# First version of a fused gated attention and top-1 expert block, with hand-written semaphores across five engines

A Trainium2 kernel in raw Bass, reviewed for correctness before it was run.

## The reference

~~~python
import numpy as np
import jax
import jax.numpy as jnp
def _softmax(x, axis=-1):
    return jax.nn.softmax(x, axis=axis)
def _gelu(x):
    return jax.nn.gelu(x, approximate=True)
def _silu(x):
    return jax.nn.silu(x)
def _sigmoid(x):
    return jax.nn.sigmoid(x)
def _layernorm(x, axis=-1, eps=1e-05):
    m = jnp.mean(x, axis=axis, keepdims=True)
    v = jnp.var(x, axis=axis, keepdims=True)
    return (x - m) / jnp.sqrt(v + eps)
def _scatter_add(tgt, idx, src, axis=0):
    return tgt.at[idx].add(src)
def _segment_sum(src, seg, n):
    return jax.ops.segment_sum(src, seg, n)
kernel_name = 'mk_flamingo_gated_d1_seqx_r8_bcef39'
def setup_inputs(seed: int=0):
    np.random.seed(seed)
    _w = jnp.asarray
    def _rec_inputs():
        import jax
        import jax.numpy as jnp
        _rk = jax.random.key(seed)
        x = 0.0001212 + 1 * jax.random.normal(jax.random.fold_in(_rk, 1), (8, 128, 128), jnp.float32)
        _lenS = 128 - jax.random.randint(jax.random.fold_in(_rk, 7), (8,), 0, max(1, 128 // 4) + 1, jnp.int32)
        _lenS2 = 128 - jax.random.randint(jax.random.fold_in(_rk, 8), (8,), 0, max(1, 128 // 4) + 1, jnp.int32)
        _ctx_1024P = jax.random.normal(jax.random.fold_in(_rk, 11), (8, 16, 128), jnp.float32)
        _ctx_1024c = jax.random.dirichlet(jax.random.fold_in(_rk, 511), 0.3 * jnp.ones((16,), jnp.float32), (8, 128))
        _ctx_1024t = jnp.einsum('bsk,bkd->bsd', _ctx_1024c, _ctx_1024P)
        _ctx_1024t = _ctx_1024t * jax.lax.rsqrt(jnp.mean(jnp.square(_ctx_1024t)) + 1e-12) * 0.953939
        ctx_1024 = -0.000125008 + 0.999885 * (_ctx_1024t + 0.3 * jax.random.normal(jax.random.fold_in(_rk, 611), (8, 128, 128), jnp.float32))
        _g = jax.random.normal(jax.random.fold_in(_rk, 9001), (2, 1), jnp.float32)
        _g = jnp.sign(_g) * jnp.maximum(jnp.abs(_g), 1.0) + (_g == 0) * 1.0
        g_xattn = _g[0]
        g_ffn = _g[1]
        return (x, ctx_1024, g_xattn, g_ffn)
    x, ctx_1024, g_xattn, g_ffn = _rec_inputs()
    def _L0_xattn_setup():
        import jax, jax.numpy as jnp
        import numpy as np
        B, L, D_MODEL, N_HEADS = (4, 1024, 128, 16)
        D_DEPTH = D_MODEL // N_HEADS
        def _split_heads(x):
            b, l, _ = x.shape
            return x.reshape(b, l, N_HEADS, D_DEPTH).transpose(0, 2, 1, 3)
        def _combine_heads(x):
            b, _, l, _ = x.shape
            return x.transpose(0, 2, 1, 3).reshape(b, l, D_MODEL)
        key = jax.random.key(seed)
        ks = jax.random.split(key, 8)
        s = 1.0 / np.sqrt(D_MODEL)
        return {'v': jax.random.normal(ks[0], (B, L, D_MODEL), dtype=jnp.float32), 'k': jax.random.normal(ks[1], (B, L, D_MODEL), dtype=jnp.float32), 'q': jax.random.normal(ks[2], (B, L, D_MODEL), dtype=jnp.float32), 'wq_w': jax.random.normal(ks[3], (D_MODEL, D_MODEL), dtype=jnp.float32) * s, 'wq_b': jnp.zeros((D_MODEL,), jnp.float32), 'wk_w': jax.random.normal(ks[4], (D_MODEL, D_MODEL), dtype=jnp.float32) * s, 'wk_b': jnp.zeros((D_MODEL,), jnp.float32), 'wv_w': jax.random.normal(ks[5], (D_MODEL, D_MODEL), dtype=jnp.float32) * s, 'wv_b': jnp.zeros((D_MODEL,), jnp.float32), 'wc_w': jax.random.normal(ks[6], (D_MODEL, D_MODEL), dtype=jnp.float32) * s, 'wc_b': jnp.zeros((D_MODEL,), jnp.float32)}
    _L0_xattn_all = _L0_xattn_setup()
    _L0_xattn_in = {k: v for k, v in _L0_xattn_all.items() if k in ('wq_w', 'wq_b', 'wk_w', 'wk_b', 'wv_w', 'wv_b', 'wc_w', 'wc_b')}
    del _L0_xattn_all
    def _L0_ffn_setup():
        import jax, jax.numpy as jnp
        import numpy as np
        B, S, D, E, F = (2, 256, 128, 8, 512)
        key = jax.random.key(seed)
        ks = jax.random.split(key, 4)
        return {'hidden_states': jax.random.normal(ks[0], (B, S, D), dtype=jnp.float32), 'Wr': jax.random.normal(ks[1], (D, E), dtype=jnp.float32) * (1.0 / np.sqrt(D)), 'W1': jax.random.normal(ks[2], (E, D, F), dtype=jnp.float32) * (1.0 / np.sqrt(D)), 'b1': jnp.zeros((E, F), dtype=jnp.float32), 'W2': jax.random.normal(ks[3], (E, F, D), dtype=jnp.float32) * (1.0 / np.sqrt(F)), 'b2': jnp.zeros((E, D), dtype=jnp.float32)}
    _L0_ffn_all = _L0_ffn_setup()
    _L0_ffn_in = {k: v for k, v in _L0_ffn_all.items() if k in ('Wr', 'W1', 'b1', 'W2', 'b2')}
    del _L0_ffn_all
    return {'x': x, 'ctx_1024': ctx_1024, 'g_xattn': g_xattn, 'g_ffn': g_ffn, 'L0_xattn_wq_w': _L0_xattn_in['wq_w'], 'L0_xattn_wq_b': _L0_xattn_in['wq_b'], 'L0_xattn_wk_w': _L0_xattn_in['wk_w'], 'L0_xattn_wk_b': _L0_xattn_in['wk_b'], 'L0_xattn_wv_w': _L0_xattn_in['wv_w'], 'L0_xattn_wv_b': _L0_xattn_in['wv_b'], 'L0_xattn_wc_w': _L0_xattn_in['wc_w'], 'L0_xattn_wc_b': _L0_xattn_in['wc_b'], 'L0_ffn_Wr': _L0_ffn_in['Wr'], 'L0_ffn_W1': _L0_ffn_in['W1'], 'L0_ffn_b1': _L0_ffn_in['b1'], 'L0_ffn_W2': _L0_ffn_in['W2'], 'L0_ffn_b2': _L0_ffn_in['b2']}
def reference(x, ctx_1024, g_xattn, g_ffn, L0_xattn_wq_w, L0_xattn_wq_b, L0_xattn_wk_w, L0_xattn_wk_b, L0_xattn_wv_w, L0_xattn_wv_b, L0_xattn_wc_w, L0_xattn_wc_b, L0_ffn_Wr, L0_ffn_W1, L0_ffn_b1, L0_ffn_W2, L0_ffn_b2):
    import jax
    import jax.numpy as jnp
    def _L0_xattn_ref(v, k, q, wq_w, wq_b, wk_w, wk_b, wv_w, wv_b, wc_w, wc_b):
        import jax, jax.numpy as jnp
        import numpy as np
        B, L, D_MODEL, N_HEADS = (4, 1024, 128, 16)
        D_DEPTH = D_MODEL // N_HEADS
        def _split_heads(x):
            b, l, _ = x.shape
            return x.reshape(b, l, N_HEADS, D_DEPTH).transpose(0, 2, 1, 3)
        def _combine_heads(x):
            b, _, l, _ = x.shape
            return x.transpose(0, 2, 1, 3).reshape(b, l, D_MODEL)
        q_heads = jax.nn.elu(_split_heads(q @ wq_w + wq_b)) + 1.0
        k_heads = jax.nn.elu(_split_heads(k @ wk_w + wk_b)) + 1.0
        v_heads = _split_heads(v @ wv_w + wv_b)
        k_cumsum = jnp.cumsum(k_heads, axis=1)
        attn_free = q_heads * (k_heads / k_cumsum) * v_heads
        return _combine_heads(attn_free) @ wc_w + wc_b
    def _L0_ffn_ref(hidden_states, Wr, W1, b1, W2, b2):
        import jax, jax.numpy as jnp
        import numpy as np
        B, S, D, E, F = (2, 256, 128, 8, 512)
        b, s, d = hidden_states.shape
        e = Wr.shape[1]
        x = hidden_states.reshape(b * s, d)
        router_logits = x @ Wr
        router_probs = jax.nn.softmax(router_logits, axis=-1)
        expert_idx = jnp.argmax(router_probs, axis=-1)
        p_max = jnp.max(router_probs, axis=-1, keepdims=True)
        def expert_mlp(w1, bb1, w2, bb2):
            h = jax.nn.gelu(x @ w1 + bb1, approximate=False)
            return h @ w2 + bb2
        outs = jax.vmap(expert_mlp)(W1, b1, W2, b2)
        onehot = jax.nn.one_hot(expert_idx, e, dtype=x.dtype)
        next_states = jnp.einsum('te,etd->td', onehot, outs)
        out = p_max * next_states
        return out.reshape(b, s, d)
    x = x + jnp.tanh(g_xattn[0]) * _L0_xattn_ref(ctx_1024, ctx_1024, _layernorm(x, axis=-1), L0_xattn_wq_w, L0_xattn_wq_b, L0_xattn_wk_w, L0_xattn_wk_b, L0_xattn_wv_w, L0_xattn_wv_b, L0_xattn_wc_w, L0_xattn_wc_b)
    x = x + jnp.tanh(g_ffn[0]) * _L0_ffn_ref(_layernorm(x, axis=-1), L0_ffn_Wr, L0_ffn_W1, L0_ffn_b1, L0_ffn_W2, L0_ffn_b2)
    return x
_drawn_inputs = setup_inputs
def setup_inputs(seed=0):
    import zlib
    import numpy as np
    out = dict(_drawn_inputs(seed))
    spreads = {'L0_xattn_wq_b': (0.0, 0.27),
     'L0_xattn_wk_b': (0.0, 0.34),
     'L0_xattn_wv_b': (0.0, 0.1),
     'L0_xattn_wc_b': (0.0, 0.1),
     'L0_ffn_b1': (0.0, 0.345),
     'L0_ffn_b2': (0.0, 0.1)}
    factors = {}
    for name, (base, spread) in spreads.items():
        noise = np.random.default_rng([zlib.crc32(name.encode()), seed]).standard_normal(out[name].shape)
        drawn = base * np.exp(spread * noise) if base else spread * noise
        out[name] = jnp.asarray(drawn.astype(out[name].dtype))
    for name, factor in factors.items():
        out[name] = (out[name] * factor).astype(out[name].dtype)
    return out
~~~

## The kernel

A first version; none has passed the check yet.

The kernel computes the whole block in one launch: layernorm, the element-wise attention with its cumulative sum over heads, the gated residual, a second layernorm, routing, and the expert MLP. Tokens are processed in two halves of 512 so that the engines overlap, each half with four PSUM banks. The head cumulative sum is one matmul against a 0/1 mask, and the reciprocal, share and product steps are split between the vector and Pool engines. Routed tokens are scattered to DRAM in 15 padded blocks of 128, and each block runs only its own expert, with W1 double-buffered by a register-indexed load.

~~~python
from contextlib import ExitStack
import concourse.bass as bass
from concourse import mybir
ALU = mybir.AluOpType
ACT = mybir.ActivationFunctionType
F32 = mybir.dt.float32
BF16 = mybir.dt.bfloat16
I32 = mybir.dt.int32
U32 = mybir.dt.uint32
AX_X = mybir.AxisListType.X
P = 128
HEADS = 16
EPS = 1e-5
NO_TOKEN = 65535
def gated_block_kernel(nc, x, ctx, g_xattn, g_ffn, wq, bq, wk, bk, wv, bv, wc, bc, wr, w1, b1, w2, b2, out):
    B, S, D = x.shape
    E, _, F = w1.shape
    T = B * S
    NT = T // P
    NH = 2
    TH = NT // NH
    W = TH * P
    FC = F // P
    BLOCKS = (T + E * (P - 1)) // P
    GROUPS = [(0, 4), (4, 8), (8, 12), (12, BLOCKS)]
    MU, RS, GATE, ID, ROW = D, D + 1, D + 2, D + 3, D + 4
    NB = F + D
    assert S == P and D == P and W == 512 and F == 512 and BLOCKS == 15 and E == 8
    x_rows = x.rearrange("b p d -> p b d")
    ctx_rows = ctx.rearrange("b p d -> p b d")
    out_rows = out.rearrange("b p d -> (b p) d")
    slots = nc.dram_tensor("slots", (BLOCKS * P, ROW), F32).ap()
    with ExitStack() as stack:
        def sb(name, shape, dt=F32):
            return stack.enter_context(nc.sbuf_tensor(name, shape, dt))
        def sem(name):
            return stack.enter_context(nc.semaphore(name))
        x_sb = sb("x_sb", [P, NT, D])
        c_sb = sb("c_sb", [P, NT, D])
        wq_sb, wk_sb, wv_sb, wc_sb = (sb(n, [P, D]) for n in ("wq_sb", "wk_sb", "wv_sb", "wc_sb"))
        wr_sb = sb("wr_sb", [P, E])
        bq_sb, bk_sb, bv_sb = (sb(n, [P, 1]) for n in ("bq_sb", "bk_sb", "bv_sb"))
        bc_sb = sb("bc_sb", [P, D])
        g_sb = sb("g_sb", [P, 2])
        be_sb = sb("be_sb", [E, NB])
        w2_sb = sb("w2_sb", [P, E, FC, D])
        diff = sb("diff", [P, P])
        ident = sb("ident", [P, P])
        diff_i = sb("diff_i", [P, P], I32)
        depth_diff = sb("depth_diff", [P, P], I32)
        same_depth = sb("same_depth", [P, P])
        minus_half = sb("minus_half", [P, TH])
        head_sum = sb("head_sum", [P, P])
        before = sb("before", [P, P], BF16)
        ones = sb("ones", [P, P], BF16)
        rev = sb("rev", [P, E])
        ediff = sb("ediff", [P, E, E])
        earlier = sb("earlier", [P, E, E])
        first_slot = sb("first_slot", [1, BLOCKS])
        no_rows = sb("no_rows", [P, BLOCKS * ROW], U32)
        stats = sb("stats", [P, NT, 6])
        mv = sb("mv", [P, NT, 2])
        xn = sb("xn", [P, NT, D])
        tg = sb("tg", [P, 2])
        xb = sb("xb", [P, NT, D])
        cT, xnT, kexp, krelu, qexp, qrelu, kf, qf, inv, share, qk, attn = (
            sb(n, [P, T]) for n in ("cT", "xnT", "kexp", "krelu", "qexp", "qrelu", "kf", "qf", "inv", "share", "qk", "attn"))
        rows = sb("rows", [P, NT, ROW])
        stats2 = sb("stats2", [P, NT, 6])
        xn2 = sb("xn2", [P, NT, D])
        xn2T = sb("xn2T", [P, T])
        logit = sb("logit", [P, NT, E])
        top = sb("top", [P, NT])
        below = sb("below", [P, NT, E])
        expo = sb("expo", [P, NT, E])
        total = sb("total", [P, NT])
        pmax = sb("pmax", [P, NT])
        hit = sb("hit", [P, NT, E])
        score = sb("score", [P, NT, E])
        best = sb("best", [P, NT])
        onehot = sb("onehot", [P, NT, E], BF16)
        padded = sb("padded", [P, E], I32)
        room = sb("room", [P, E], I32)
        eprod = sb("eprod", [P, E, E])
        base = sb("base", [P, E])
        stop_of = sb("stop_of", [1, E])
        passed = sb("passed", [1, BLOCKS, E])
        eb_f = sb("eb_f", [1, BLOCKS])
        eb = sb("eb", [1, BLOCKS], I32)
        place = sb("place", [P, NT, E])
        placed = sb("placed", [P, NT, E])
        pos_f = sb("pos_f", [P, NT])
        pos = sb("pos", [P, NT], I32)
        b_hi, b_mid, b_lo = (sb(n, [E, NB], BF16) for n in ("b_hi", "b_mid", "b_lo"))
        b_r1 = sb("b_r1", [E, NB])
        b_r2 = sb("b_r2", [E, NB])
        b_parts = sb("b_parts", [3, E, NB], BF16)
        slot_rows = sb("slot_rows", [P, BLOCKS, ROW])
        sx = sb("sx", [P, BLOCKS, D])
        sxT = sb("sxT", [P, BLOCKS, P])
        w1_sb = sb("w1_sb", [P, 2, F])
        hid = sb("hid", [P, 2, FC, P])
        res = sb("res", [P, BLOCKS, D])
        ps = [stack.enter_context(nc.psum_tensor(f"ps{i}", [P, 512], F32)) for i in range(8)]
        x_in = [sem(f"x_in{h}") for h in range(NH)]
        c_in = [sem(f"c_in{h}") for h in range(NH)]
        wk_in, wq_in, wv_in, g_in, bc_in, wc_in, wr_in, be_in, bparts_in, w2_in = (
            sem(n) for n in ("wk_in", "wq_in", "wv_in", "g_in", "bc_in", "wc_in", "wr_in", "be_in", "bparts_in", "w2_in"))
        slots_cleared, slots_written = sem("slots_cleared"), sem("slots_written")
        rows_in = [sem(f"rows_in{g}") for g in range(len(GROUPS))]
        w1_in = [sem("w1_in0"), sem("w1_in1")]
        stored = sem("stored")
        diff_made, ident_made, masks_made, ones_made, norow_made, ids_made, iotas_made = (
            sem(n) for n in ("diff_made", "ident_made", "masks_made", "ones_made", "norow_made", "ids_made", "iotas_made"))
        half_made, eps_done, eps2_done = sem("half_made"), sem("eps_done"), sem("eps2_done")
        inv_done = sem("inv_done")
        depth_made, earlier_made = sem("depth_made"), sem("earlier_made")
        (st_done, mv_done, rstd_done, xn_done, cT_ps, cT_done, xnT_ps, xnT_done, k_ps, q_ps, v_ps, sum_ps,
         k_act, q_act, kf_done, qf_done, share_done, qk_done, attn_done, tg_done, xb_done, y_ps, x1_done) = (
            sem(n) for n in ("st_done", "mv_done", "rstd_done", "xn_done", "cT_ps", "cT_done", "xnT_ps", "xnT_done",
                             "k_ps", "q_ps", "v_ps", "sum_ps", "k_act", "q_act", "kf_done", "qf_done",
                             "share_done", "qk_done", "attn_done", "tg_done", "xb_done", "y_ps", "x1_done"))
        (st2_done, mv2_done, rstd2_done, xn2_done, xn2T_ps, xn2T_done, logit_ps, logit_done, top_done, below_done,
         expo_done, total_done, pmax_done, gate_done, hit_done, score_done, best_done, onehot_done, count_ps,
         route_step, eb_done, place_done, pos_done) = (
            sem(n) for n in ("st2_done", "mv2_done", "rstd2_done", "xn2_done", "xn2T_ps", "xn2T_done", "logit_ps",
                             "logit_done", "top_done", "below_done", "expo_done", "total_done", "pmax_done",
                             "gate_done", "hit_done", "score_done", "best_done", "onehot_done", "count_ps",
                             "route_step", "eb_done", "place_done", "pos_done"))
        bsplit, sx_done, sxT_ps, sxT_done, h_ps, hid_done, e_ps, res_done = (
            sem(n) for n in ("bsplit", "sx_done", "sxT_ps", "sxT_done", "h_ps", "hid_done", "e_ps", "res_done"))
        block = stack.enter_context(nc.Block())
        @block.sync
        def _(sp):
            for h in range(NH):
                t = slice(h * TH, (h + 1) * TH)
                sp.dma_start(x_sb[:, t, :], x_rows[:, t, :]).then_inc(x_in[h], 16)
                sp.dma_start(c_sb[:, t, :], ctx_rows[:, t, :]).then_inc(c_in[h], 16)
            sp.dma_start(wc_sb[:], wc).then_inc(wc_in, 16)
            sp.dma_start(wr_sb[:], wr).then_inc(wr_in, 16)
            sp.wait_ge(norow_made, 1)
            sp.dma_start(slots.rearrange("(p b) r -> p (b r)", p=P),
                         no_rows[:].bitcast(F32)).then_inc(slots_cleared, 16)
            sp.wait_ge(bsplit, 5)
            for j, part in enumerate((b_hi, b_mid, b_lo)):
                sp.dma_start(b_parts[j:j + 1, :, :], part[:]).then_inc(bparts_in, 16)
            sp.dma_start(w2_sb[:], w2.rearrange("e (c p) d -> p e c d", p=P)).then_inc(w2_in, 16)
            sp.wait_ge(slots_written, 16 * NT)
            for g, (a, z) in enumerate(GROUPS):
                sp.dma_start(slot_rows[:, a:z, :],
                             slots[a * P:z * P, :].rearrange("(b p) r -> p b r", p=P)).then_inc(rows_in[g], 16)
            def load_w1(b, u):
                e = sp.value_load(eb[0:1, bass.ds(b, 1)], min_val=0, max_val=E - 1)
                sp.dma_start(w1_sb[:, u, :], w1[bass.ds(e, 1), :, :].rearrange("o d f -> d (o f)")).then_inc(w1_in[u], 16)
            sp.wait_ge(eb_done, 1)
            load_w1(0, 0)
            load_w1(1, 1)
            with sp.Fori(1, BLOCKS // 2) as i:
                for u in range(2):
                    sp.wait_ge(h_ps, 2 * i + u - 1)
                    load_w1(2 * i + u, u)
            sp.wait_ge(h_ps, BLOCKS - 2)
            load_w1(BLOCKS - 1, 0)
        @block.gpsimd
        def _(pool):
            pool.iota(diff[:], [[1, P]], base=P, channel_multiplier=-1,
                      allow_small_or_imprecise_dtypes=True).then_inc(diff_made, 1)
            pool.memset(minus_half[:], -0.5).then_inc(half_made, 1)
            pool.memset(no_rows[:], NO_TOKEN).then_inc(norow_made, 1)
            pool.memset(ones[:], 1.0).then_inc(ones_made, 1)
            pool.iota(rows[:, :, ID].bitcast(I32), [[P, NT]], base=0, channel_multiplier=1).then_inc(ids_made, 1)
            pool.iota(rev[:], [[-1, E]], base=E, channel_multiplier=0,
                      allow_small_or_imprecise_dtypes=True).then_inc(iotas_made, 1)
            pool.iota(ediff[:], [[1, E], [-1, E]], base=0, channel_multiplier=0,
                      allow_small_or_imprecise_dtypes=True).then_inc(iotas_made, 1)
            pool.iota(first_slot[:], [[P, BLOCKS]], base=0, channel_multiplier=0,
                      allow_small_or_imprecise_dtypes=True).then_inc(iotas_made, 1)
            def rstd(h, var, var_done, eps_done, done):
                pool.wait_ge(var_done, (h + 1) * TH)
                pool.tensor_scalar(var, var, EPS, None, ALU.add).then_inc(eps_done, 1)
                pool.wait_ge(eps_done, h + 1)
                pool.tensor_tensor(var, var, minus_half[:], ALU.pow).then_inc(done, 1)
            pool.wait_ge(half_made, 1)
            for h in range(NH):
                rstd(h, mv[:, h * TH:(h + 1) * TH, 1], mv_done, eps_done, rstd_done)
            for h in range(NH):
                s = slice(h * W, (h + 1) * W)
                pool.wait_ge(inv_done, h + 1)
                pool.wait_ge(kf_done, h + 1)
                pool.tensor_tensor(share[:, s], kf[:, s], inv[:, s], ALU.mult).then_inc(share_done, 1)
                pool.wait_ge(qf_done, h + 1)
                pool.wait_ge(share_done, h + 1)
                pool.tensor_tensor(qk[:, s], qf[:, s], share[:, s], ALU.mult).then_inc(qk_done, 1)
            for h in range(NH):
                rstd(h, rows[:, h * TH:(h + 1) * TH, RS], mv2_done, eps2_done, rstd2_done)
            pool.wait_ge(slots_cleared, 16)
            pool.wait_ge(ids_made, 1)
            pool.wait_ge(gate_done, 1)
            pool.wait_ge(pos_done, 1)
            for t in range(NT):
                pool.indirect_dma_start(
                    out=slots, out_offset=bass.IndirectOffsetOnAxis(ap=pos[:, t:t + 1].bitcast(U32), axis=0),
                    in_=rows[:, t, :], in_offset=None).then_inc(slots_written, 16)
            for b in range(BLOCKS):
                pool.wait_ge(res_done, b + 1)
                pool.indirect_dma_start(
                    out=out_rows,
                    out_offset=bass.IndirectOffsetOnAxis(ap=slot_rows[:, b, ID:ID + 1].bitcast(U32), axis=0),
                    in_=res[:, b, :], in_offset=None, bounds_check=T - 1, oob_is_err=False).then_inc(stored, 16)
            pool.wait_ge(stored, 16 * BLOCKS)
        @block.scalar
        def _(act):
            act.dma_start(wk_sb[:], wk).then_inc(wk_in, 16)
            act.dma_start(bk_sb[:], bk.rearrange("(d o) -> d o", o=1)).then_inc(wk_in, 16)
            act.dma_start(wq_sb[:], wq).then_inc(wq_in, 16)
            act.dma_start(bq_sb[:], bq.rearrange("(d o) -> d o", o=1)).then_inc(wq_in, 16)
            act.dma_start(wv_sb[:], wv).then_inc(wv_in, 16)
            act.dma_start(bv_sb[:], bv.rearrange("(d o) -> d o", o=1)).then_inc(wv_in, 16)
            act.dma_start(g_sb[:, 0:1], g_xattn.partition_broadcast(P)).then_inc(g_in, 16)
            act.dma_start(g_sb[:, 1:2], g_ffn.partition_broadcast(P)).then_inc(g_in, 16)
            act.dma_start(bc_sb[:], bc.partition_broadcast(P)).then_inc(bc_in, 16)
            act.dma_start(be_sb[:, 0:F], b1).then_inc(be_in, 16)
            act.dma_start(be_sb[:, F:NB], b2).then_inc(be_in, 16)
            act.wait_ge(g_in, 32)
            act.activation(tg[:], g_sb[:], ACT.Tanh).then_inc(tg_done, 1)
            for h in range(NH):
                s = slice(h * W, (h + 1) * W)
                act.wait_ge(cT_ps, h + 1)
                act.activation(cT[:, s], ps[4 * h][:], ACT.Copy).then_inc(cT_done, 1)
                act.wait_ge(k_ps, h + 1)
                act.wait_ge(wk_in, 32)
                act.activation(kexp[:, s], ps[4 * h + 2][:], ACT.Exp, bias=bk_sb[:]).then_inc(k_act, 1)
                act.activation(krelu[:, s], ps[4 * h + 2][:], ACT.Relu, bias=bk_sb[:]).then_inc(k_act, 1)
                act.wait_ge(q_ps, h + 1)
                act.wait_ge(wq_in, 32)
                act.activation(qexp[:, s], ps[4 * h + 3][:], ACT.Exp, bias=bq_sb[:]).then_inc(q_act, 1)
                act.activation(qrelu[:, s], ps[4 * h + 3][:], ACT.Relu, bias=bq_sb[:]).then_inc(q_act, 1)
            for h in range(NH):
                s = slice(h * W, (h + 1) * W)
                act.wait_ge(xn2T_ps, h + 1)
                act.activation(xn2T[:, s], ps[4 * h + 3][:], ACT.Copy).then_inc(xn2T_done, 1)
            act.wait_ge(below_done, 1)
            act.activation(expo[:], below[:], ACT.Exp).then_inc(expo_done, 1)
            for g, (a, z) in enumerate(GROUPS):
                act.wait_ge(sxT_ps, g + 1)
                act.activation(sxT[:, a:z, :], ps[4 + g][:, 0:(z - a) * P].rearrange("p (b s) -> p b s", s=P),
                               ACT.Copy).then_inc(sxT_done, 1)
            def gelu(b, u):
                act.wait_ge(h_ps, b + 1)
                act.activation(hid[:, u, :, :], ps[u][:].rearrange("p (c s) -> p c s", c=FC),
                               ACT.Gelu).then_inc(hid_done, 1)
            gelu(0, 0)
            gelu(1, 1)
            with act.Fori(1, BLOCKS // 2) as i:
                for u in range(2):
                    act.wait_ge(e_ps, 2 * i + u - 1)
                    gelu(2 * i + u, u)
            act.wait_ge(e_ps, BLOCKS - 2)
            gelu(BLOCKS - 1, 0)
        @block.vector
        def _(dve):
            dve.wait_ge(diff_made, 1)
            dve.tensor_scalar(ident[:], diff[:], float(P), None, ALU.is_equal).then_inc(ident_made, 1)
            dve.tensor_copy(diff_i[:], diff[:]).then_inc(depth_made, 1)
            dve.wait_ge(depth_made, 1)
            dve.tensor_scalar(depth_diff[:], diff_i[:], D // HEADS - 1, None, ALU.bitwise_and).then_inc(depth_made, 1)
            dve.wait_ge(depth_made, 2)
            dve.tensor_scalar(same_depth[:], depth_diff[:], 0.0, None, ALU.is_equal).then_inc(depth_made, 1)
            dve.tensor_scalar(before[:], diff[:], float(P), None, ALU.is_gt).then_inc(masks_made, 1)
            for h in range(NH):
                dve.wait_ge(x_in[h], 16)
                for t in range(h * TH, (h + 1) * TH):
                    dve.bn_stats(stats[:, t, :], x_sb[:, t, :]).then_inc(st_done, 1)
                for t in range(h * TH, (h + 1) * TH):
                    dve.wait_ge(st_done, t + 1)
                    dve.bn_aggr(mv[:, t, :], stats[:, t, :]).then_inc(mv_done, 1)
                ts = slice(h * TH, (h + 1) * TH)
                dve.wait_ge(rstd_done, h + 1)
                for t in range(h * TH, (h + 1) * TH):
                    last = dve.tensor_scalar(xn[:, t, :], x_sb[:, t, :], mv[:, t, 0:1], mv[:, t, 1:2],
                                             ALU.subtract, ALU.mult)
                last.then_inc(xn_done, 1)
            dve.wait_ge(depth_made, 3)
            dve.scalar_tensor_tensor(head_sum[:], diff[:], float(P), same_depth[:], ALU.is_ge, ALU.mult).then_inc(masks_made, 1)
            dve.wait_ge(tg_done, 1)
            dve.wait_ge(bc_in, 16)
            for h in range(NH):
                ts = slice(h * TH, (h + 1) * TH)
                s = slice(h * W, (h + 1) * W)
                A, Bk, C = ps[4 * h], ps[4 * h + 1], ps[4 * h + 2]
                dve.wait_ge(xnT_ps, h + 1)
                dve.tensor_copy(xnT[:, s], Bk[:]).then_inc(xnT_done, 1)
                dve.scalar_tensor_tensor(xb[:, ts, :], bc_sb[:].unsqueeze(1).broadcast_to([P, TH, D]), tg[:, 0:1],
                                         x_sb[:, ts, :], ALU.mult, ALU.add).then_inc(xb_done, 1)
                dve.wait_ge(k_act, 2 * h + 2)
                dve.scalar_tensor_tensor(kf[:, s], kexp[:, s], 1.0, krelu[:, s], ALU.min, ALU.add).then_inc(kf_done, 1)
                dve.wait_ge(q_act, 2 * h + 2)
                dve.scalar_tensor_tensor(qf[:, s], qexp[:, s], 1.0, qrelu[:, s], ALU.min, ALU.add).then_inc(qf_done, 1)
                dve.wait_ge(sum_ps, h + 1)
                dve.reciprocal(inv[:, s], Bk[:]).then_inc(inv_done, 1)
            dve.wait_ge(wv_in, 32)
            for h in range(NH):
                ts = slice(h * TH, (h + 1) * TH)
                s = slice(h * W, (h + 1) * W)
                A, Bk, C = ps[4 * h], ps[4 * h + 1], ps[4 * h + 2]
                dve.wait_ge(v_ps, h + 1)
                dve.wait_ge(qk_done, h + 1)
                dve.scalar_tensor_tensor(attn[:, s], A[:], bv_sb[:], qk[:, s], ALU.add, ALU.mult).then_inc(attn_done, 1)
            for h in range(NH):
                ts = slice(h * TH, (h + 1) * TH)
                C = ps[4 * h + 2]
                dve.wait_ge(y_ps, h + 1)
                dve.wait_ge(xb_done, h + 1)
                dve.scalar_tensor_tensor(rows[:, ts, 0:D], C[:].rearrange("p (t d) -> p t d", d=D), tg[:, 0:1],
                                         xb[:, ts, :], ALU.mult, ALU.add).then_inc(x1_done, 1)
                dve.wait_ge(x1_done, h + 1)
                for t in range(h * TH, (h + 1) * TH):
                    dve.bn_stats(stats2[:, t, :], rows[:, t, 0:D]).then_inc(st2_done, 1)
                for t in range(h * TH, (h + 1) * TH):
                    dve.wait_ge(st2_done, t + 1)
                    dve.bn_aggr(rows[:, t, MU:MU + 2], stats2[:, t, :]).then_inc(mv2_done, 1)
                dve.wait_ge(rstd2_done, h + 1)
                for t in range(h * TH, (h + 1) * TH):
                    last = dve.tensor_scalar(xn2[:, t, :], rows[:, t, 0:D], rows[:, t, MU:MU + 1], rows[:, t, RS:RS + 1],
                                             ALU.subtract, ALU.mult)
                last.then_inc(xn2_done, 1)
            dve.wait_ge(be_in, 32)
            dve.tensor_copy(b_hi[:], be_sb[:]).then_inc(bsplit, 1)
            dve.wait_ge(bsplit, 1)
            dve.tensor_tensor(b_r1[:], be_sb[:], b_hi[:], ALU.subtract).then_inc(bsplit, 1)
            dve.wait_ge(bsplit, 2)
            dve.tensor_copy(b_mid[:], b_r1[:]).then_inc(bsplit, 1)
            dve.wait_ge(bsplit, 3)
            dve.tensor_tensor(b_r2[:], b_r1[:], b_mid[:], ALU.subtract).then_inc(bsplit, 1)
            dve.wait_ge(bsplit, 4)
            dve.tensor_copy(b_lo[:], b_r2[:]).then_inc(bsplit, 1)
            dve.wait_ge(iotas_made, 3)
            dve.tensor_scalar(earlier[:], ediff[:], 0.0, None, ALU.is_gt).then_inc(earlier_made, 1)
            te = [P, NT, E]
            for h in range(NH):
                dve.wait_ge(logit_ps, h + 1)
                dve.tensor_copy(logit[:, h * TH:(h + 1) * TH, :],
                                ps[4 * h][:, 0:TH * E].rearrange("p (t e) -> p t e", e=E)).then_inc(logit_done, 1)
            dve.wait_ge(logit_done, NH)
            dve.reduce_max(top[:], logit[:], AX_X).then_inc(top_done, 1)
            dve.wait_ge(top_done, 1)
            dve.tensor_tensor(hit[:], logit[:], top[:].unsqueeze(2).broadcast_to(te), ALU.is_equal).then_inc(hit_done, 1)
            dve.tensor_tensor(below[:], logit[:], top[:].unsqueeze(2).broadcast_to(te), ALU.subtract).then_inc(below_done, 1)
            dve.wait_ge(hit_done, 1)
            dve.tensor_tensor(score[:], hit[:], rev[:].unsqueeze(1).broadcast_to(te), ALU.mult).then_inc(score_done, 1)
            dve.wait_ge(score_done, 1)
            dve.reduce_max(best[:], score[:], AX_X).then_inc(best_done, 1)
            dve.wait_ge(best_done, 1)
            dve.tensor_tensor(onehot[:], score[:], best[:].unsqueeze(2).broadcast_to(te), ALU.is_equal).then_inc(onehot_done, 1)
            dve.wait_ge(expo_done, 1)
            dve.reduce_sum(total[:], expo[:], AX_X).then_inc(total_done, 1)
            dve.wait_ge(total_done, 1)
            dve.reciprocal(pmax[:], total[:]).then_inc(pmax_done, 1)
            dve.wait_ge(pmax_done, 1)
            dve.tensor_scalar(rows[:, :, GATE], pmax[:], tg[:, 1:2], None, ALU.mult).then_inc(gate_done, 1)
            rank, many = ps[1][:, 0:NT * E], ps[1][:, NT * E:NT * E + E]
            dve.wait_ge(count_ps, 1)
            dve.tensor_scalar(padded[:], many, float(P - 1), None, ALU.add).then_inc(route_step, 1)
            dve.wait_ge(route_step, 1)
            dve.tensor_scalar(room[:], padded[:], 7, 7, ALU.logical_shift_right, ALU.logical_shift_left).then_inc(route_step, 1)
            dve.wait_ge(route_step, 2)
            dve.wait_ge(earlier_made, 1)
            dve.tensor_tensor(eprod[:], earlier[:], room[:].unsqueeze(1).broadcast_to([P, E, E]), ALU.mult).then_inc(route_step, 1)
            dve.wait_ge(route_step, 3)
            dve.reduce_sum(base[:], eprod[:], AX_X).then_inc(route_step, 1)
            dve.wait_ge(route_step, 4)
            dve.tensor_tensor(place[:], rank.rearrange("p (t e) -> p t e", e=E),
                              base[:].unsqueeze(1).broadcast_to(te), ALU.add).then_inc(route_step, 1)
            dve.wait_ge(route_step, 5)
            dve.tensor_tensor(placed[:], place[:], onehot[:], ALU.mult).then_inc(route_step, 1)
            dve.wait_ge(route_step, 6)
            dve.reduce_sum(pos_f[:], placed[:], AX_X).then_inc(route_step, 1)
            dve.wait_ge(route_step, 7)
            dve.tensor_copy(pos[:], pos_f[:]).then_inc(pos_done, 1)
            be = [1, BLOCKS, E]
            dve.tensor_tensor(stop_of[:], base[0:1, :], room[0:1, :], ALU.add).then_inc(route_step, 1)
            dve.wait_ge(route_step, 8)
            dve.tensor_tensor(passed[:], stop_of[:].unsqueeze(1).broadcast_to(be),
                              first_slot[:].unsqueeze(2).broadcast_to(be), ALU.is_le).then_inc(route_step, 1)
            dve.wait_ge(route_step, 9)
            dve.reduce_sum(eb_f[:], passed[:], AX_X).then_inc(route_step, 1)
            dve.wait_ge(route_step, 10)
            dve.tensor_scalar(eb[:], eb_f[:], float(E - 1), None, ALU.min).then_inc(eb_done, 1)
            for g, (a, z) in enumerate(GROUPS):
                dve.wait_ge(rows_in[g], 16)
                for b in range(a, z):
                    last = dve.tensor_scalar(sx[:, b, :], slot_rows[:, b, 0:D], slot_rows[:, b, MU:MU + 1],
                                             slot_rows[:, b, RS:RS + 1], ALU.subtract, ALU.mult)
                last.then_inc(sx_done, 1)
            def residual(b, u):
                dve.wait_ge(e_ps, b + 1)
                dve.scalar_tensor_tensor(res[:, bass.ds(b, 1), :].rearrange("p o d -> p (o d)"), ps[2 + u][:, 0:D],
                                         slot_rows[:, bass.ds(b, 1), GATE],
                                         slot_rows[:, bass.ds(b, 1), 0:D].rearrange("p o d -> p (o d)"),
                                         ALU.mult, ALU.add).then_inc(res_done, 1)
            with dve.Fori(0, BLOCKS // 2) as i:
                for u in range(2):
                    residual(2 * i + u, u)
            residual(BLOCKS - 1, 0)
        @block.tensor
        def _(pe):
            def turn(dst, src):
                return pe.transpose(dst, src, ident[:])
            pe.wait_ge(ident_made, 1)
            for h in range(NH):
                A, Bk, C, Q = (ps[4 * h + j] for j in range(4))
                s = slice(h * W, (h + 1) * W)
                pe.wait_ge(c_in[h], 16)
                for t in range(TH):
                    mm = turn(A[:, t * P:(t + 1) * P], c_sb[:, h * TH + t, :])
                mm.then_inc(cT_ps, 1)
                pe.wait_ge(xn_done, h + 1)
                for t in range(TH):
                    mm = turn(Bk[:, t * P:(t + 1) * P], xn[:, h * TH + t, :])
                mm.then_inc(xnT_ps, 1)
                pe.wait_ge(cT_done, h + 1)
                pe.wait_ge(wk_in, 32)
                pe.matmul(C[:], wk_sb[:], cT[:, s], start=True, stop=True).then_inc(k_ps, 1)
                pe.wait_ge(xnT_done, h + 1)
                pe.wait_ge(wq_in, 32)
                pe.matmul(Q[:], wq_sb[:], xnT[:, s], start=True, stop=True).then_inc(q_ps, 1)
                pe.wait_ge(wv_in, 32)
                pe.matmul(A[:], wv_sb[:], cT[:, s], start=True, stop=True).then_inc(v_ps, 1)
            pe.wait_ge(masks_made, 2)
            for h in range(NH):
                s = slice(h * W, (h + 1) * W)
                pe.wait_ge(kf_done, h + 1)
                pe.matmul(ps[4 * h + 1][:], head_sum[:], kf[:, s], start=True, stop=True).then_inc(sum_ps, 1)
            pe.wait_ge(wc_in, 16)
            for h in range(NH):
                pe.wait_ge(attn_done, h + 1)
                for t in range(TH):
                    mm = pe.matmul(ps[4 * h + 2][:, t * P:(t + 1) * P], attn[:, (h * TH + t) * P:(h * TH + t + 1) * P],
                                   wc_sb[:], start=True, stop=True)
                mm.then_inc(y_ps, 1)
            pe.wait_ge(wr_in, 16)
            for h in range(NH):
                pe.wait_ge(xn2_done, h + 1)
                for t in range(TH):
                    mm = turn(ps[4 * h + 3][:, t * P:(t + 1) * P], xn2[:, h * TH + t, :])
                mm.then_inc(xn2T_ps, 1)
                pe.wait_ge(xn2T_done, h + 1)
                for t in range(TH):
                    mm = pe.matmul(ps[4 * h][:, t * E:(t + 1) * E], xn2T[:, (h * TH + t) * P:(h * TH + t + 1) * P],
                                   wr_sb[:], start=True, stop=True)
                mm.then_inc(logit_ps, 1)
            pe.wait_ge(ones_made, 1)
            pe.wait_ge(onehot_done, 1)
            R = ps[1]
            pe.matmul(R[:, 0:NT * E], before[:], onehot[:], start=True, stop=False)
            for t in range(NT - 1):
                later = NT - 1 - t
                pe.matmul(R[:, (t + 1) * E:NT * E].rearrange("p (t e) -> p t e", e=E), ones[:],
                          onehot[:, t:t + 1, :].broadcast_to([P, later, E]),
                          start=False, stop=(later == 1), skip_group_check=True)
            for t in range(NT):
                mm = pe.matmul(R[:, NT * E:NT * E + E], ones[:], onehot[:, t, :], start=(t == 0), stop=(t == NT - 1))
            mm.then_inc(count_ps, 1)
            for g, (a, z) in enumerate(GROUPS):
                pe.wait_ge(sx_done, g + 1)
                for b in range(a, z):
                    mm = turn(ps[4 + g][:, (b - a) * P:(b - a + 1) * P], sx[:, b, :])
                mm.then_inc(sxT_ps, 1)
            def hidden(b, u, nth):
                e = pe.value_load(eb[0:1, bass.ds(b, 1)], min_val=0, max_val=E - 1)
                pe.wait_ge(w1_in[u], 16 * nth)
                for c in range(FC):
                    to = ps[u][:, c * P:(c + 1) * P]
                    pe.matmul(to, b_parts[:, bass.ds(e, 1), c * P:(c + 1) * P].rearrange("k o f -> k (o f)"),
                              ones[0:3, :], start=True, stop=False)
                    mm = pe.matmul(to, w1_sb[:, u, c * P:(c + 1) * P],
                                   sxT[:, bass.ds(b, 1), :].rearrange("p o s -> p (o s)"), start=False, stop=True)
                mm.then_inc(h_ps, 1)
            def result(b, u):
                e = pe.value_load(eb[0:1, bass.ds(b, 1)], min_val=0, max_val=E - 1)
                to = ps[2 + u][:, 0:D]
                pe.matmul(to, ones[0:3, :], b_parts[:, bass.ds(e, 1), F:NB].rearrange("k o f -> k (o f)"),
                          start=True, stop=False)
                pe.wait_ge(hid_done, b + 1)
                for c in range(FC):
                    mm = pe.matmul(to, hid[:, u, c, :], w2_sb[:, bass.ds(e, 1), c, :].rearrange("p o d -> p (o d)"),
                                   start=False, stop=(c == FC - 1))
                mm.then_inc(e_ps, 1)
            pe.wait_ge(eb_done, 1)
            pe.wait_ge(bparts_in, 48)
            pe.wait_ge(w2_in, 16)
            pe.wait_ge(sxT_done, len(GROUPS))
            hidden(0, 0, 1)
            hidden(1, 1, 1)
            result(0, 0)
            hidden(2, 0, 2)
            result(1, 1)
            with pe.Fori(1, BLOCKS // 2) as i:
                hidden(2 * i + 1, 1, i + 1)
                pe.wait_ge(res_done, 2 * i - 1)
                result(2 * i, 0)
                hidden(2 * i + 2, 0, i + 2)
                pe.wait_ge(res_done, 2 * i)
                result(2 * i + 1, 1)
            pe.wait_ge(res_done, BLOCKS - 2)
            result(BLOCKS - 1, 0)
_INS = ['x', 'ctx_1024', 'g_xattn', 'g_ffn', 'L0_xattn_wq_w', 'L0_xattn_wq_b', 'L0_xattn_wk_w', 'L0_xattn_wk_b',
        'L0_xattn_wv_w', 'L0_xattn_wv_b', 'L0_xattn_wc_w', 'L0_xattn_wc_b', 'L0_ffn_Wr', 'L0_ffn_W1', 'L0_ffn_b1',
        'L0_ffn_W2', 'L0_ffn_b2']
_OUTS = [((8, 128, 128), 'float32')]
def kernel(**inputs):
    import numpy as _np
    import concourse.bacc as _bacc
    from concourse import mybir as _mybir
    from concourse.bass_utils import run_bass_kernel_spmd as _run
    nc = _bacc.Bacc("TRN2", target_bir_lowering=False, num_devices=1)
    arrays, args = {}, []
    for name in _INS:
        a = _np.ascontiguousarray(inputs[name])
        arrays[f"in_{name}_dram"] = a
        args.append(nc.dram_tensor(f"in_{name}_dram", a.shape, _mybir.dt.from_np(a.dtype), kind="ExternalInput").ap())
    for i, (shape, dtype) in enumerate(_OUTS):
        dt = _mybir.dt.from_np(_np.dtype(dtype))
        args.append(nc.dram_tensor(f"out_{i}_dram", shape, dt, kind="ExternalOutput").ap())
    gated_block_kernel(nc, *args)
    r = _run(nc, [arrays], core_ids=[0])
    return r.results[0]["out_0_dram"]
~~~

## The check

The check is the build for the chip, then a run in the instruction-level simulator with its race detector on. The run must end, and the outputs must be finite and agree with the reference within bounds. The ways it can end:

A. it passes
B. a data race: two accesses to the same memory (SBUF, PSUM or DRAM) that nothing orders, a PSUM bank conflict among them
C. a semaphore race: a wait that different increments can meet, or an increment or clear that is not ordered with a wait and can change what the wait sees
D. deadlock or hang: instructions wait on each other for ever, whether the build finds the cycle, the simulator stops, or the run times out
E. NaN or inf turns up in an output or on the way
F. wrong values: finite, but they differ from the reference by more than the check allows
G. a read of memory that was never written or still holds another tile's data, or an access out of bounds
H. the build refuses the kernel: no space, an operand or instruction that the hardware rules do not allow, or a check of the builder such as low-precision accumulation
I. the chip stops the program with an error

## The review, before the run

**Cross-engine order in the attention phase (highest risk).** Each engine runs its stream in order, so the waits must be compared in issue order.

The tensor engine has two consecutive loops over `h`. The first does the transposes and the k, q and v matmuls for both halves, and contains `pe.wait_ge(xnT_done, h + 1)`. Only after it come `pe.wait_ge(masks_made, 2)` and the second loop, whose `head_sum` matmul carries `.then_inc(sum_ps, 1)`. No other instruction increments `sum_ps`.

The vector engine has one loop that covers both stages. Per half it does `dve.tensor_copy(xnT[:, s], Bk[:]).then_inc(xnT_done, 1)`, then `xb`, `kf`, `qf`, then `dve.wait_ge(sum_ps, h + 1)` and the reciprocal. No other instruction increments `xnT_done`.

With numbers:
- Vector, h=0: `xnT_done`=1, `kf_done`=1, `qf_done`=1, then it waits for `sum_ps` >= 1.
- Tensor, h=0: k, q and v are issued. At h=1 it does both transposes (`xn_done`=2 was reached earlier) and the k matmul, then waits for `xnT_done` >= 2.
- The second `xnT_done` lies behind the vector engine's wait for `sum_ps` >= 1. The first `sum_ps` lies behind the tensor engine's wait for `xnT_done` >= 2.

This is a closed cycle that does not depend on timing. The Trainium skill's TensorE page says that only weight loads are pulled ahead and that matmuls stay in program order, so the sum matmul cannot move forward.

The rest stops behind it. Scalar waits for `q_ps` >= 2, Pool for `inv_done` >= 1, and sync for `bsplit` >= 5. Moving the reciprocal into a later vector loop, or issuing each half's sum before the next half's q stage, would break the cycle.

**Before that point.**
- The masks are ordered by `diff_made` and `depth_made` 1 to 3; `head_sum` selects j >= p with (j-p)%8 == 0, the right cumulative sum over heads.
- Layernorm: `mv_done` reaches 4 then 8; Pool's add and power are separated by `eps_done`; the vector engine resumes on `rstd_done`.
- Bank `ps[4h]` is rewritten by v only after `cT_done`; `ps[4h+1]` is rewritten only after `xnT_done`. The halves use disjoint banks.
- `wk_in`, `wq_in`, `wv_in` and `g_in` each wait for the full 32. No early read precedes its writer.

**After that point, if reached.**
- `ps[4h+2]` and `ps[4h+3]` are reused behind `attn_done` and `xn2_done`, which follow the vector waits on `k_act` and `q_act`.
- `route_step` counts 1 to 10, matching its waits. `bparts_in` needs 48 and gets three DMAs.
- W1: buffer 0 is loaded 8 times and buffer 1 7 times. `hidden(2i+1,1,i+1)` and `hidden(2i+2,0,i+2)` ask for exactly those counts, and each reload waits until the buffer's previous block has raised `h_ps`.
- `hid` reuse is guarded by `e_ps`, and result banks `ps[2]` and `ps[3]` by `res_done`.
- The count group's `start=True` shares `ps[1]` with the rank sums, but in order of issue those are finished by then, and of the written-bits and data only written-bits are cleared.
- Padding rows hold bits 65535: tiny finite floats, and an ID dropped by `bounds_check=T - 1`.
- 1024 tokens with 8 experts need at most 15 blocks. SBUF use is near 173 KB per partition, and there are about 90 semaphores.

**Build doubts.** The `b_parts[j:j + 1, :, :]` copy has shape [1, 8, 640] against [8, 640], and Pool's `ALU.pow` needs builder support. Neither is settled by the code, so a refusal before the run keeps a small chance. The eight scatters into `slots` have no order among themselves, but they lie beyond the hang.

The place that deserves least trust is `dve.wait_ge(sum_ps, h + 1)` inside the loop that also produces `xnT` for the next half.

A 2%, B 2%, C 1%, D 87%, E 0.5%, F 1%, G 0.5%, H 5.5%, I 0.5%
Forecast: D.

## The result

The version deadlocked.

~~~text
DeadlockException: Deadlock detected!
simulate(): machine quiescent with 11 timeline(s) still parked — deadlock:
  core 0 I-185: parked on SemWait { wait: SyncWait { sync_type: semaphore, id: 133, ant_name: Some("inv_done"), wait_mode: sem_ge_imm, wait_value: Some(1), wait_reg: None }, receive_overhead_ns: 8 }
  core 0 I-325: parked on SemWait { wait: SyncWait { sync_type: semaphore, id: 145, ant_name: Some("q_ps"), wait_mode: sem_ge_imm, wait_value: Some(2), wait_reg: None }, receive_overhead_ns: 4 }
  core 0 I-428: parked on SemWait { wait: SyncWait { sync_type: semaphore, id: 147, ant_name: Some("sum_ps"), wait_mode: sem_ge_imm, wait_value: Some(1), wait_reg: None }, receive_overhead_ns: 7 }
  core 0 I-430: parked on DeviceAcquire { device: Engine { engine: DVE, component: WAIT_STAGE }, role: OTHER, parts: DeviceParts { mask: 65535, mode: 0 } }
  core 0 I-431: parked on DeviceAcquire { device: Engine { engine: DVE, component: WAIT_STAGE }, role: OTHER, parts: DeviceParts { mask: 65535, mode: 0 } }
  core 0 I-433: parked on DeviceAcquire { device: Engine { engine: DVE, component: WAIT_STAGE }, role: OTHER, parts: DeviceParts { mask: 65535, mode: 0 } }
  core 0 I-435: parked on DeviceAcquire { device: Engine { engine: DVE, component: WAIT_STAGE }, role: OTHER, parts: DeviceParts { mask: 65535, mode: 0 } }
  core 0 I-437: parked on DeviceAcquire { device: Engine { engine: DVE, component: WAIT_STAGE }, role: OTHER, parts: DeviceParts { mask: 65535, mode: 0 } }
  core 0 I-440: parked on DeviceAcquire { device: Engine { engine: DVE, component: WAIT_STAGE }, role: OTHER, parts: DeviceParts { mask: 65535, mode: 0 } }
  core 0 I-61: parked on SemWait { wait: SyncWait { sync_type: semaphore, id: 182, ant_name: Some("bsplit"), wait_mode: sem_ge_imm, wait_value: Some(5), wait_reg: None }, receive_overhead_ns: 0 }
  core 0 I-653: parked on SemWait { wait: SyncWait { sync_type: semaphore, id: 143, ant_name: Some("xnT_done"), wait_mode: sem_ge_imm, wait_value: Some(2), wait_reg: None }, receive_overhead_ns: 12 }
  Core 0: DVE waits for PE, PE waits for DVE.
  The program has branches, so an instruction said to be still to come may never run.
  Core 0: DVE is stuck at I-428 (Reciprocal, kernel.py:300): sum_ps (Sem147) is 0 and must be >= 1. PE I-659 (Matmult, kernel.py:433) would add 1, but comes 4 instructions after I-653, where PE is stuck; 1 more instruction would add to it.
[cut]
~~~

## The repair

A later version passed the same check. Against the failing version:

~~~diff
--- before.py
+++ after.py
@@ -149,18 +149,18 @@
             for g, (a, z) in enumerate(GROUPS):
                 sp.dma_start(slot_rows[:, a:z, :],
                              slots[a * P:z * P, :].rearrange("(b p) r -> p b r", p=P)).then_inc(rows_in[g], 16)
-            def load_w1(b, u):
+            def load_w1(b, u, used):
                 e = sp.value_load(eb[0:1, bass.ds(b, 1)], min_val=0, max_val=E - 1)
+                if used is not None:
+                    sp.wait_ge(h_ps, used)
                 sp.dma_start(w1_sb[:, u, :], w1[bass.ds(e, 1), :, :].rearrange("o d f -> d (o f)")).then_inc(w1_in[u], 16)
             sp.wait_ge(eb_done, 1)
-            load_w1(0, 0)
-            load_w1(1, 1)
+            load_w1(0, 0, None)
+            load_w1(1, 1, None)
             with sp.Fori(1, BLOCKS // 2) as i:
                 for u in range(2):
-                    sp.wait_ge(h_ps, 2 * i + u - 1)
-                    load_w1(2 * i + u, u)
-            sp.wait_ge(h_ps, BLOCKS - 2)
-            load_w1(BLOCKS - 1, 0)
+                    load_w1(2 * i + u, u, 2 * i + u - 1)
+            load_w1(BLOCKS - 1, 0, BLOCKS - 2)
         @block.gpsimd
         def _(pool):
             pool.iota(diff[:], [[1, P]], base=P, channel_multiplier=-1,
@@ -296,8 +296,9 @@
                 dve.scalar_tensor_tensor(kf[:, s], kexp[:, s], 1.0, krelu[:, s], ALU.min, ALU.add).then_inc(kf_done, 1)
                 dve.wait_ge(q_act, 2 * h + 2)
                 dve.scalar_tensor_tensor(qf[:, s], qexp[:, s], 1.0, qrelu[:, s], ALU.min, ALU.add).then_inc(qf_done, 1)
+            for h in range(NH):
                 dve.wait_ge(sum_ps, h + 1)
-                dve.reciprocal(inv[:, s], Bk[:]).then_inc(inv_done, 1)
+                dve.reciprocal(inv[:, h * W:(h + 1) * W], ps[4 * h + 1][:]).then_inc(inv_done, 1)
             dve.wait_ge(wv_in, 32)
             for h in range(NH):
                 ts = slice(h * TH, (h + 1) * TH)
@@ -452,12 +453,12 @@
             pe.wait_ge(ones_made, 1)
             pe.wait_ge(onehot_done, 1)
             R = ps[1]
-            pe.matmul(R[:, 0:NT * E], before[:], onehot[:], start=True, stop=False)
+            pe.matmul(R[:, 0:NT * E], before[:], onehot[:], start=True, stop=True)
             for t in range(NT - 1):
                 later = NT - 1 - t
                 pe.matmul(R[:, (t + 1) * E:NT * E].rearrange("p (t e) -> p t e", e=E), ones[:],
                           onehot[:, t:t + 1, :].broadcast_to([P, later, E]),
-                          start=False, stop=(later == 1), skip_group_check=True)
+                          start=False, stop=True, skip_group_check=True)
             for t in range(NT):
                 mm = pe.matmul(R[:, NT * E:NT * E + E], ones[:], onehot[:, t, :], start=(t == 0), stop=(t == NT - 1))
             mm.then_inc(count_ps, 1)
@@ -476,9 +477,11 @@
                     mm = pe.matmul(to, w1_sb[:, u, c * P:(c + 1) * P],
                                    sxT[:, bass.ds(b, 1), :].rearrange("p o s -> p (o s)"), start=False, stop=True)
                 mm.then_inc(h_ps, 1)
-            def result(b, u):
+            def result(b, u, read):
                 e = pe.value_load(eb[0:1, bass.ds(b, 1)], min_val=0, max_val=E - 1)
                 to = ps[2 + u][:, 0:D]
+                if read is not None:
+                    pe.wait_ge(res_done, read)
                 pe.matmul(to, ones[0:3, :], b_parts[:, bass.ds(e, 1), F:NB].rearrange("k o f -> k (o f)"),
                           start=True, stop=False)
                 pe.wait_ge(hid_done, b + 1)
@@ -492,18 +495,15 @@
             pe.wait_ge(sxT_done, len(GROUPS))
             hidden(0, 0, 1)
             hidden(1, 1, 1)
-            result(0, 0)
+            result(0, 0, None)
             hidden(2, 0, 2)
-            result(1, 1)
+            result(1, 1, None)
             with pe.Fori(1, BLOCKS // 2) as i:
                 hidden(2 * i + 1, 1, i + 1)
-                pe.wait_ge(res_done, 2 * i - 1)
-                result(2 * i, 0)
+                result(2 * i, 0, 2 * i - 1)
                 hidden(2 * i + 2, 0, i + 2)
-                pe.wait_ge(res_done, 2 * i)
-                result(2 * i + 1, 1)
-            pe.wait_ge(res_done, BLOCKS - 2)
-            result(BLOCKS - 1, 0)
+                result(2 * i + 1, 1, 2 * i)
+            result(BLOCKS - 1, 0, BLOCKS - 2)
 _INS = ['x', 'ctx_1024', 'g_xattn', 'g_ffn', 'L0_xattn_wq_w', 'L0_xattn_wq_b', 'L0_xattn_wk_w', 'L0_xattn_wk_b',
         'L0_xattn_wv_w', 'L0_xattn_wv_b', 'L0_xattn_wc_w', 'L0_xattn_wc_b', 'L0_ffn_Wr', 'L0_ffn_W1', 'L0_ffn_b1',
         'L0_ffn_W2', 'L0_ffn_b2']
~~~

## Which parts matter

Each of these was run through the same check:

- only the part of the repair at lines 152 to 163 (from `def load_w1(b, u):`) of the failing version: deadlocked, as before
- only the part of the repair at lines 455 to 455 (from `pe.matmul(R[:, 0:NT * E], before[:], onehot[:], start=True, stop=False`) of the failing version: deadlocked, as before
- only the part of the repair at lines 460 to 460 (from `start=False, stop=(later == 1), skip_group_check=True)`) of the failing version: deadlocked, as before
- the repair without its part at lines 152 to 163 (from `def load_w1(b, u):`) of the failing version: passed the check
- the repair without its part at lines 299 to 300 (from `dve.wait_ge(sum_ps, h + 1)`) of the failing version: deadlocked, as before
- the repair without its part at lines 460 to 460 (from `start=False, stop=(later == 1), skip_group_check=True)`) of the failing version: passed the check

## Why

**The fault.** The vector engine and the tensor engine run the attention phase in incompatible orders.

On the vector engine, one loop over `h` takes a half from the `xnT` copy to the reciprocal. Its order is `dve.tensor_copy(xnT[:, s], Bk[:]).then_inc(xnT_done, 1)`, then `xb`, `kf`, `qf`, and last `dve.wait_ge(sum_ps, h + 1)` with `dve.reciprocal(inv[:, s], Bk[:])`. The second trip's `xnT` copy therefore stands behind the first trip's wait for `sum_ps` >= 1.

On the tensor engine, the work is in two loops. The first does transposes and the k, q and v matmuls for both halves, with `pe.wait_ge(xnT_done, h + 1)` before the q matmul. Only the second loop issues the `head_sum` matmul with `.then_inc(sum_ps, 1)`. The first `sum_ps` increment therefore stands behind the first loop's second-trip wait, `xnT_done` >= 2.

**Order of events.**
- Trip h=0 on both engines runs until `xnT_done` = 1 and `kf_done` = 1. The vector engine then waits for `sum_ps` >= 1.
- The tensor engine goes on to trip h=1, does the transposes and the k matmul, and waits for `xnT_done` >= 2.
- The copy that would raise `xnT_done` to 2 comes later in the vector stream. The matmul that would raise `sum_ps` to 1 comes later in the tensor stream. Neither semaphore has another producer.

The tool names exactly this pair: "DVE is stuck at I-428 (Reciprocal, kernel.py:300): sum_ps (Sem147) is 0 and must be >= 1", and the matmul that would add 1 "comes 4 instructions after I-653, where PE is stuck". I-653 is parked on `xnT_done` with value 2.

The other semaphore waits follow from the cycle. The scalar engine waits for `q_ps` >= 2, which the blocked h=1 q matmul would give. Pool waits for `inv_done` >= 1, which the blocked reciprocal would give. Sync waits for `bsplit` >= 5, which comes much later in the vector stream. Six more DVE instructions are parked on the engine's wait stage.

**What the repair does.** It closes the vector loop after `qf` and opens a new `for h in range(NH):` that holds only the `sum_ps` wait and the reciprocal. Both `xnT` copies now precede any wait for `sum_ps`. `xnT_done` reaches 2, the tensor engine finishes its first loop, and the sum matmuls follow. The reciprocal now names `ps[4 * h + 1][:]` and `inv[:, h * W:(h + 1) * W]` directly, because `s` and `Bk` would otherwise keep the previous loop's last values.

This is a cure and does not silence the check: the order of the vector stream changes, and no wait is dropped.

**What the runs decide.** The repair without lines 299 to 300 deadlocked as before, so that part is necessary. The `load_w1` part at 152 to 163 and the stop flag at 460 are each not needed: in separate runs the repair passed without the one and without the other. Each of those two alone, and line 455 alone, left the deadlock in place.

**What stays open.** Lines 299 to 300 applied alone: not run. The repair without the `stop=True` at line 455, or without moving the `res_done` wait into `result`: not run. The flag at line 455 and the `res_done` move lie past the cycle, so the failing run says nothing about them. They cannot be the cause of this deadlock, but whether the check would have objected to them afterwards is not shown. Dropping 152 to 163 and 460 together is also not run.

## On a chip

It would hang a chip as well: each engine waits for an increment that stands later in the other's stream. This rests on the code's order and on the Trainium skill, whose TensorE page has VectorE as a strict FIFO and matmuls in program order, and whose page "Debugging Trainium Hangs" lists unsatisfiable semaphore waits as a cause of hangs. No chip run is shown.

## The review in hindsight

The review was right, and the deciding step was to set the two streams side by side in issue order and put numbers on them: the second `xnT_done` "lies behind the vector engine's wait for `sum_ps` >= 1", and the first `sum_ps` behind the wait for `xnT_done` >= 2. It also checked that each semaphore has only one producing instruction, which closes the way out. Its three secondary stalls, scalar on `q_ps` >= 2, Pool on `inv_done` >= 1 and sync on `bsplit` >= 5, all appear in the message. Its first proposed fix, a later vector loop for the reciprocal, is the one the repair uses.

Its build doubts, the `b_parts` copy and Pool's `ALU.pow`, did not materialise; the repair leaves both lines alone and passed.

One thing it did not discuss is the stop flags of the rank sums in `ps[1]`. Its words "finished by then" hold for the order of issue, since every rank matmul stands before the count matmuls. The first matmul has `stop=False`, and `stop=(later == 1)` is true only for the loop's last matmul, the one that writes only the last columns. The repair changes both lines. With line 455 changed, line 460 proved unneeded; whether line 455 matters was not run.

## What to carry to other kernels

When two engines pass results back and forth over a loop, write down each engine's issue order across trips, not just within one. If one engine finishes a stage for all halves before the next stage and its partner finishes all stages of one half first, look for a wait on a late stage that stands before the early stage of the next half. Matching totals of increments and waits do not exclude such a cycle: here each semaphore had enough increments, but they stood in the wrong place. In this kernel the repair split the vector loop at the point where the tensor engine's loops are split, so that both `xnT` copies precede the first `sum_ps` wait; after such a split, go through the order of all waits and the reuse of buffers again.
